# A change to a kernel

A Trainium2 kernel in Tile for eight cores. Each change is traced through the code before it is run; then its result is given, and at the end why.

## The inputs

From the reference program:

~~~python
kernel_name = 'mk_adj_preln_d2_adj_r2_8fb99b'
~~~

The reference program's inputs, by name, type and shape, before any split over the cores:

~~~text
x: bfloat16 [2048, 256]
adj: bfloat16 [2048, 2048]
L0_gnn_W_sa: bfloat16 [256, 256]
L0_gnn_a_sa: bfloat16 [1, 512]
L0_gnn_W_gcnb: bfloat16 [256, 256]
L0_gnn_b_gcnb: bfloat16 [256]
L0_gnn_Wa: bfloat16 [1, 512]
L0_gnn_ba: bfloat16 [1]
L0_gnn_Wb: bfloat16 [1, 512]
L0_gnn_bb: bfloat16 [1]
L1_gnn_weight: bfloat16 [256, 256]
L1_gnn_bias: bfloat16 [256]
L1_gnn_node_w: bfloat16 [256, 1]
L1_gnn_edge_w: bfloat16 [256, 256]
~~~

## The kernel

This version passes the check below.

~~~python
from concourse import mybir
from concourse.masks import make_identity
A = mybir.AluOpType
F = mybir.ActivationFunctionType
E = mybir.EngineType
f32 = mybir.dt.float32
bf = mybir.dt.bfloat16
X = mybir.AxisListType.X
NEG = -9000000000000000.0
def input_shard_spec():
    eight = ("core_a", "core_b", "hbm")
    return {"x": (eight, None), "adj": (eight, None)}
def kernel(tc, ins, outs):
    with tc.manual_schedule(engines={E.PE, E.DVE, E.Activation, E.Pool, E.SP}):
        emit(tc, ins, outs)
def emit(tc, ins, outs):
    nc = tc.nc
    out = outs[0]
    V, S, G, T = nc.vector, nc.scalar, nc.gpsimd, nc.tensor
    sp, ac = nc.sync, nc.scalar
    with tc.sbuf_pool(name="sb", bufs=1) as sb, tc.sbuf_pool(name="wk", bufs=2) as wk, tc.psum_pool(
        name="ps", bufs=1
    ) as ps:
        def bank(b, shape, dt, name):
            return ps.tile(list(shape), dt, name=name, offset=2048 * b)
        def late(dma, after):
            tc.add_manual_dep(
                dma.ins,
                after.ins.name,
                mybir.DependencyInfo(mybir.DependencyClass.Sync, mybir.DependencyReason.DATA),
                reason="keep the DMA engines free for the exchange",
            )
        sra = sb.tile([128, 8, 2], f32, name="sra")
        h0a = [sb.tile([128, 8, 256], bf, name=f"h0a{t}") for t in range(2)]
        hwa = sb.tile([128, 8, 516], bf, name="hwa")
        kTa = [sb.tile([128, 8, 256], bf, name=f"kTa{t}") for t in range(2)]
        supa = [sb.tile([128, 8, 129], f32, name=f"supa{t}") for t in range(2)]
        oa = [sb.tile([128, 8, 256], bf, name=f"oa{t}") for t in range(2)]
        xb = sb.tile([128, 2, 256], bf, name="xb")
        sp.dma_start(out=xb[:], in_=ins["x"][:, :].rearrange("(t p) d -> p t d", p=128))
        Wsa = sb.tile([128, 2, 256], bf, name="Wsa")
        sp.dma_start(out=Wsa[:], in_=ins["L0_gnn_W_sa"][:, :].rearrange("(k p) h -> p k h", p=128))
        rowA = sb.tile([4, 128], bf, name="rowA")
        sp.dma_start(out=rowA[:], in_=ins["L0_gnn_a_sa"][:, :].rearrange("o (r c) -> (o r) c", c=128))
        adj = sb.tile([128, 2, 2048], bf, name="adj")
        adjv = ins["adj"][:, :].rearrange("(t p) j -> p t j", p=128)
        for h in range(2):
            sp.dma_start(out=adj[:, :, h * 1024 : h * 1024 + 1024], in_=adjv[:, :, h * 1024 : h * 1024 + 1024])
        rowB = sb.tile([10, 128], bf, name="rowB")
        sp.dma_start(out=rowB[0:4, :], in_=ins["L0_gnn_Wa"][:, :].rearrange("o (r c) -> (o r) c", c=128))
        sp.dma_start(out=rowB[4:8, :], in_=ins["L0_gnn_Wb"][:, :].rearrange("o (r c) -> (o r) c", c=128))
        sp.dma_start(out=rowB[8:10, :], in_=ins["L1_gnn_node_w"][:, :].rearrange("(r c) o -> (r o) c", c=128))
        brow = sb.tile([128, 258], bf, name="brow")
        G.memset(brow[:], 0.0)
        row0 = sb.tile([128, 128], bf, name="row0")
        G.memset(row0[:], 0.0)
        G.memset(row0[0:1, :], 1.0)
        sp.dma_start(out=brow[0:1, 0:256], in_=ins["L0_gnn_b_gcnb"][:].unsqueeze(0))
        sp.dma_start(out=brow[0:1, 256:257], in_=ins["L0_gnn_ba"][:].unsqueeze(0))
        sp.dma_start(out=brow[0:1, 257:258], in_=ins["L0_gnn_bb"][:].unsqueeze(0))
        half = sb.tile([128, 2], f32, name="half")
        V.memset(half[:], -0.5)
        ones = sb.tile([128, 128], bf, name="ones")
        V.memset(ones[:], 1.0)
        onesf = sb.tile([128, 128], f32, name="onesf")
        V.memset(onesf[:], 1.0)
        tbl = sb.tile([128, 2], f32, name="tbl")
        S.activation(tbl[:], half[:], F.Exp)
        idn = sb.tile([128, 128], bf, name="idn")
        make_identity(nc, idn[:])
        cc_ctx = tc.collective(
            replica_groups=[list(range(8))],
            shared_outs=[t[:] for t in (sra, *h0a, hwa, *kTa, *supa, *oa)],
            sems=10,
        )
        with cc_ctx as cc:
            def bcast(i, dst, src):
                inc = cc.remote_dma_broadcast_einops(dst, src, remote_sem=cc.sems[i], repeat="R p f -> S p R f")
                cc.wait_inc(cc.sems[i], inc, acquire=[dst])
                return cc.last_trigger
            def spin(dst, n):
                for _ in range(n):
                    T.matmul(dst, lhsT=ones[:], rhs=ones[:, 0:1].to_broadcast([128, 512]), start=True, stop=True)
            warm = bank(0, [128, 512], f32, "warm")
            spin(warm[:], 5)
            st = sb.tile([128, 2, 6], f32, name="st")
            mv = sb.tile([128, 2, 2], f32, name="mv")
            ve = sb.tile([128, 2], f32, name="ve")
            r0 = sb.tile([128, 2], f32, name="r0")
            for t in range(2):
                V.bn_stats(st[:, t], xb[:, t])
            for t in range(2):
                V.bn_aggr(mv[:, t], st[:, t])
            V.tensor_scalar(ve[:], mv[:, :, 1], 1e-5, None, A.add)
            G.tensor_tensor(r0[:], ve[:], half[:], A.pow)
            hc = sb.tile([128, 2, 256], f32, name="hc")
            h0 = sb.tile([128, 2, 256], bf, name="h0")
            for t in range(2):
                V.tensor_scalar(hc[:, t], xb[:, t], mv[:, t, 0:1], 0.0, A.subtract, A.max)
            wtp = [bank(1 + 4 * hk, [128, 256], bf, f"wtp{hk}") for hk in range(2)]
            WsT = sb.tile([128, 2, 256], bf, name="WsT")
            for hk in range(2):
                for dk in range(2):
                    T.transpose(wtp[hk][:, dk * 128 : dk * 128 + 128], Wsa[:, dk, hk * 128 : hk * 128 + 128], idn[:])
                S.copy(WsT[:, hk], wtp[hk][:])
            ctp = bank(2, [128, 4], bf, "ctp")
            T.transpose(ctp[:], rowA[:], idn[0:4, 0:4])
            colA = sb.tile([128, 4], bf, name="colA")
            V.tensor_copy(colA[:], ctp[:])
            spin(warm[:], 1)
            wrp = bank(3, [128, 256], f32, "wrp")
            for hk in range(2):
                T.matmul(
                    wrp[:],
                    lhsT=colA[:, 2 + hk : 3 + hk].to_broadcast([128, 128]),
                    rhs=WsT[:, hk],
                    start=hk == 0,
                    stop=hk == 1,
                )
            wlp = bank(6, [128, 2], f32, "wlp")
            for dk in range(2):
                for hk in range(2):
                    T.matmul(
                        wlp[:, dk : dk + 1],
                        lhsT=WsT[:, hk, dk * 128 : dk * 128 + 128],
                        rhs=colA[:, hk : hk + 1],
                        start=hk == 0,
                        stop=hk == 1,
                    )
            adjT = sb.tile([128, 16, 256], bf, name="adjT")
            adp = []
            def adj_tr(q):
                adp.append(bank((4, 1, 6, 7)[q], [128, 4, 256], bf, f"adp{q}"))
                for jj in range(4):
                    J = 2 * (4 * (q // 2) + jj) + q % 2
                    for t in range(2):
                        T.transpose(adp[q][:, jj, t * 128 : t * 128 + 128], adj[:, t, J * 128 : J * 128 + 128], idn[:])
            S.activation(h0[:, 0], hc[:, 0], F.Copy, scale=r0[:, 0:1])
            V.tensor_scalar(h0[:, 1], hc[:, 1], r0[:, 1:2], None, A.mult)
            raw = sb.tile([128, 2], f32, name="raw")
            srm = sb.tile([128, 2], f32, name="srm")
            whi = sb.tile([128, 2], bf, name="whi")
            wlo = sb.tile([128, 2], bf, name="wlo")
            for t in range(2):
                junk = wk.tile([128, 256], f32, name="junk")
                V.tensor_tensor_reduce(junk[:], hc[:, t], wrp[:], 1.0, 0.0, A.mult, A.add, raw[:, t : t + 1])
                if t == 0:
                    V.tensor_copy(whi[:], wlp[:])
            V.tensor_tensor(wlo[:], wlp[:], whi[:], A.subtract)
            V.tensor_tensor(srm[:], raw[:], r0[:], A.mult)
            bcast(0, sra[:], srm[:])
            for t in range(2):
                bcast(1 + t, h0a[t][:], h0[:, t])
            htp = bank(2, [128, 2, 256], bf, "htp")
            for t in (1, 0):
                for k in range(2):
                    T.transpose(htp[:, k, t * 128 : t * 128 + 128], h0[:, t, k * 128 : k * 128 + 128], idn[:])
            hT = sb.tile([128, 2, 256], bf, name="hT")
            S.copy(hT[:], htp[:])
            adj_tr(0)
            slp = bank(5, [128, 256], f32, "slp")
            n = 0
            for k in range(2):
                for w in (whi, wlo):
                    T.matmul(slp[:], lhsT=w[:, k : k + 1].to_broadcast([128, 128]), rhs=hT[:, k], start=n == 0, stop=n == 3)
                    n += 1
            bjo = sb.tile([128, 2], f32, name="bjo")
            S.activation(bjo[:], srm[:], F.Exp, scale=-0.01)
            slb = sb.tile([128, 256], f32, name="slb")
            S.copy(slb[:], slp[:])
            V.tensor_copy(adjT[:, 0:4], adp[0][:])
            adj_tr(1)
            ctb = bank(0, [128, 10], bf, "ctb")
            colB = sb.tile([128, 10], bf, name="colB")
            T.transpose(ctb[:], rowB[:], idn[0:10, 0:10])
            hwp = bank(3, [128, 2, 256], f32, "hwp")
            for t in range(2):
                for k in range(2):
                    T.matmul(hwp[:, t], lhsT=hT[:, k, t * 128 : t * 128 + 128], rhs=Wsa[:, k], start=k == 0, stop=k == 1)
            slc = bank(4, [128, 2], f32, "slc")
            for t in range(2):
                n = 0
                for k in range(2):
                    for w in (whi, wlo):
                        T.matmul(
                            slc[:, t : t + 1],
                            lhsT=hT[:, k, t * 128 : t * 128 + 128],
                            rhs=w[:, k : k + 1],
                            start=n == 0,
                            stop=n == 3,
                        )
                        n += 1
            adj_tr(2)
            adj_tr(3)
            hw = sb.tile([128, 2, 258], bf, name="hw")
            for c in range(2):
                G.tensor_copy(hw[:, :, 256 + c], bjo[:])
            S.copy(adjT[:, 4:8], adp[1][:])
            S.copy(colB[:], ctb[:])
            for t in range(2):
                mark = S.activation(hw[:, t, 0:256], hwp[:, t], F.Copy, scale=bjo[:, t : t + 1])
            epb = sb.tile([128, 2], f32, name="epb")
            S.activation(epb[:], slc[:], F.Exp, scale=0.01)
            hwv = hwa[:].rearrange("p r (t f) -> p r t f", t=2)
            Wgx = sb.tile([128, 2, 258], bf, name="Wgx")
            late(sp.dma_start(out=Wgx[:, :, 0:256], in_=ins["L0_gnn_W_gcnb"][:, :].rearrange("(k p) h -> p k h", p=128)), mark)
            Ew = sb.tile([128, 2, 256], bf, name="Ew")
            sp.dma_start(out=Ew[:], in_=ins["L1_gnn_edge_w"][:, :].rearrange("(k p) h -> p k h", p=128))
            Wt = sb.tile([128, 2, 256], bf, name="Wt")
            sp.dma_start(out=Wt[:], in_=ins["L1_gnn_weight"][:, :].rearrange("(k p) h -> p k h", p=128))
            biasb = sb.tile([128, 256], bf, name="biasb")
            sp.dma_start(out=biasb[:], in_=ins["L1_gnn_bias"][:].partition_broadcast(128))
            ET = sb.tile([128, 16, 256], bf, name="ET")
            BIG = 1.0e9
            nms, zts = [], []
            def nm_g(g):
                nm = wk.tile([128, 4, 256], bf, name="nm")
                V.tensor_scalar(nm[:], adjT[:, g * 4 : g * 4 + 4], 0.0, BIG, A.is_equal, A.mult)
                nms.append(nm)
                zts.append(wk.tile([128, 4, 256], f32, name="zt", bufs=3))
            def sr_col(g, jj):
                return sra[:, 4 * (g // 2) + jj, g % 2 : g % 2 + 1]
            def z_g(g, lo, hi):
                for jj in range(lo, hi):
                    V.scalar_tensor_tensor(zts[g][:, jj], slb[:], sr_col(g, jj), nms[g][:, jj], A.add, A.max)
            zps = {}
            def z_pool_a(g, jj):
                zps[g] = wk.tile([128, 256], f32, name="zp")
                G.tensor_scalar(zps[g][:], slb[:], sr_col(g, jj), 0.0, A.add, A.max)
            def z_pool_b(g, jj):
                G.tensor_tensor(zts[g][:, jj], zps[g][:], nms[g][:, jj], A.add)
            def exp_g(g):
                S.activation(ET[:, g * 4 : g * 4 + 4], zts[g][:], F.Exp, scale=-0.99)
            agg = bank(0, [128, 512], f32, "agg")
            def t_mm(g):
                t = g % 2
                for rr in range(4):
                    r = 4 * (g // 2) + rr
                    for k in range(2):
                        T.matmul(
                            agg[:, k * 256 : k * 256 + 256],
                            lhsT=h0a[t][:, r, k * 128 : k * 128 + 128],
                            rhs=adjT[:, g * 4 + rr],
                            start=g == 0 and rr == 0 and k == 0,
                            stop=g == 3 and rr == 3 and k == 1,
                        )
            xbps = []
            def xb_bias(t):
                xbp = bank((2, 5)[t], [128, 258], f32, f"xbp{t}")
                xbps.append(xbp)
                T.matmul(xbp[:], lhsT=row0[:], rhs=brow[:], start=True, stop=False)
                for k in range(2):
                    T.matmul(
                        xbp[:, 256:258],
                        lhsT=hT[:, k, t * 128 : t * 128 + 128],
                        rhs=colB[:, 2 + k : 7 + k : 4],
                        start=False,
                        stop=False,
                    )
            nm_g(0)
            z_pool_a(1, 3)
            bcast(3, hwa[:], hw[:].rearrange("p t f -> p (t f)"))
            z_g(0, 0, 4)
            xb_bias(0)
            xb_bias(1)
            t_mm(0)
            nm_g(1)
            z_pool_b(1, 3)
            z_pool_a(2, 3)
            S.copy(adjT[:, 8:12], adp[2][:])
            exp_g(0)
            S.copy(adjT[:, 12:16], adp[3][:])
            z_g(1, 0, 3)
            t_mm(1)
            nm_g(2)
            z_pool_b(2, 3)
            z_pool_a(3, 3)
            exp_g(1)
            z_g(2, 0, 3)
            t_mm(2)
            nm_g(3)
            z_pool_b(3, 3)
            exp_g(2)
            z_g(3, 0, 3)
            t_mm(3)
            V.tensor_scalar(epb[:], epb[:], 1e-5, None, A.mult)
            TT = sb.tile([128, 2, 256], bf, name="TT")
            S.copy(TT[:], agg[:].rearrange("p (k i) -> p k i", k=2))
            exp_g(3)
            for k in range(2):
                V.tensor_copy(Wgx[:, k, 256:258], colB[:, k : 5 + k : 4])
            nmask = sb.tile([128, 2, 2048], bf, name="nmask")
            V.tensor_scalar(nmask[:, 0], adj[:, 0], 0.0, -NEG, A.is_le, A.mult)
            xh = sb.tile([128, 2, 256], f32, name="xh")
            V.tensor_scalar(xh[:], xb[:], 0.5, None, A.add)
            xa = [bank((1, 4)[t], [128, 257], f32, f"xa{t}") for t in range(2)]
            def u_mm(ti, lo, hi):
                for Q in range(lo, hi):
                    q = Q // 4
                    r, tj = 4 * (q // 2) + Q % 4, q % 2
                    T.matmul(
                        xa[ti][:],
                        lhsT=ET[:, Q, ti * 128 : ti * 128 + 128],
                        rhs=hwv[:, r, tj, 0:257],
                        start=Q == 0,
                        stop=Q == 15,
                    )
            atts, xbss, cas = [], [], []
            def xb_mm(t):
                for k in range(2):
                    T.matmul(xbps[t][:], lhsT=TT[:, k, t * 128 : t * 128 + 128], rhs=Wgx[:, k], start=False, stop=k == 1)
            u_mm(0, 0, 12)
            xb_mm(0)
            xb_mm(1)
            u_mm(0, 12, 16)
            for t in range(2):
                att = sb.tile([128, 2], f32, name=f"att{t}")
                S.activation(att[:], xbps[t][:, 256:258], F.Tanh, scale=0.5)
                atts.append(att)
            def xbs_t(t):
                att = atts[t]
                V.tensor_scalar(att[:], att[:], 0.5, 0.5, A.mult, A.add)
                xbs = sb.tile([128, 256], f32, name=f"xbs{t}")
                V.tensor_scalar(xbs[:], xbps[t][:, 0:256], att[:, 1:2], None, A.mult)
                xbss.append(xbs)
            u_mm(1, 0, 16)
            etp = bank(6, [128, 2, 256], bf, "etp")
            for hk in range(2):
                for dk in range(2):
                    T.transpose(etp[:, hk, dk * 128 : dk * 128 + 128], Ew[:, dk, hk * 128 : hk * 128 + 128], idn[:])
            EwT = sb.tile([128, 2, 256], bf, name="EwT")
            M = sb.tile([128, 2, 256], bf, name="M")
            mps = bank(7, [128, 512], f32, "mps")
            def m_mm():
                for dk in range(2):
                    for hk in range(2):
                        T.matmul(
                            mps[:, dk * 256 : dk * 256 + 256],
                            lhsT=EwT[:, hk, dk * 128 : dk * 128 + 128],
                            rhs=EwT[:, hk],
                            start=hk == 0,
                            stop=hk == 1,
                        )
            x1 = sb.tile([128, 2, 256], f32, name="x1")
            x1b = sb.tile([128, 2, 256], f32, name="x1b")
            h1 = sb.tile([128, 2, 256], bf, name="h1")
            h1T = sb.tile([128, 2, 2, 128], bf, name="h1T")
            gT = sb.tile([128, 2, 2, 128], bf, name="gT")
            sup = [sb.tile([128, 129], f32, name=f"sup{t}") for t in range(2)]
            y = sb.tile([128, 2, 256], f32, name="y")
            th = sb.tile([128, 2, 256], f32, name="th")
            st1 = sb.tile([128, 2, 6], f32, name="st1")
            mv1 = sb.tile([128, 2, 2], f32, name="mv1")
            ve1 = sb.tile([128, 2], f32, name="ve1")
            r1 = sb.tile([128, 2], f32, name="r1")
            c1 = sb.tile([128, 2, 256], f32, name="c1")
            ca = sb.tile([128, 2, 2], f32, name="ca")
            def tail_y(t):
                V.scalar_tensor_tensor(y[:, t], xa[t][:, 0:256], ca[:, t, 1:2], xbss[t][:], A.mult, A.add)
                S.activation(th[:, t], y[:, t], F.Tanh, scale=0.5)
            def tail_x(t):
                V.scalar_tensor_tensor(x1[:, t], th[:, t], 0.5, xh[:, t], A.mult, A.add)
            def tail_b(t):
                V.bn_stats(st1[:, t], x1[:, t])
            def tail_a(t):
                V.bn_aggr(mv1[:, t], st1[:, t])
            def tail_v(t):
                V.tensor_scalar(ve1[:, t : t + 1], mv1[:, t, 1:2], 1e-5, None, A.add)
                G.tensor_tensor(r1[:, t : t + 1], ve1[:, t : t + 1], half[:, 0:1], A.pow)
            def tail_m(t):
                V.tensor_scalar(c1[:, t], x1[:, t], mv1[:, t, 0:1], 0.0, A.subtract, A.max)
            def tail_h(t):
                V.tensor_scalar(h1[:, t], c1[:, t], r1[:, t : t + 1], None, A.mult)
                h1p = bank((0, 1)[t], [128, 2, 128], bf, f"h1p{t}")
                for k in range(2):
                    T.transpose(h1p[:, k], h1[:, t, k * 128 : k * 128 + 128], idn[:])
                return h1p
            def tail_t(t, h1p):
                V.tensor_copy(h1T[:, t], h1p[:])
                bcast(4 + t, kTa[t][:], h1T[:, t].rearrange("p k i -> p (k i)"))
            def tail_c(t, i):
                if i == 0:
                    V.tensor_tensor(ca[:, t, 0:1], xa[t][:, 256:257], epb[:, t : t + 1], A.add)
                elif i == 1:
                    V.reciprocal(ca[:, t, 0:1], ca[:, t, 0:1])
                else:
                    V.tensor_tensor(ca[:, t, 1:2], ca[:, t, 0:1], atts[t][:, 0:1], A.mult)
            def tail_g(t):
                gp = bank((3, 4)[t], [128, 2, 128], f32, f"gp{t}")
                for dk in range(2):
                    for k in range(2):
                        T.matmul(gp[:, dk], lhsT=M[:, k, dk * 128 : dk * 128 + 128], rhs=h1T[:, t, k], start=k == 0, stop=k == 1)
                S.activation(gT[:, t], gp[:], F.Copy, scale=-1.0)
            def tail_s(t):
                sup_p = bank(6 + t, [128, 257], f32, f"supp{t}")
                for k in range(2):
                    T.matmul(sup_p[:, 0:256], lhsT=h1T[:, t, k], rhs=Wt[:, k], start=k == 0, stop=k == 1)
                for k in range(2):
                    T.matmul(sup_p[:, 256:257], lhsT=h1T[:, t, k], rhs=colB[:, 8 + k : 9 + k], start=k == 0, stop=k == 1)
                S.copy(sup[t][:, 0:128].bitcast(bf), sup_p[:, 0:256])
                S.copy(sup[t][:, 128:129], sup_p[:, 256:257])
            xbs_t(0)
            for i in range(3):
                tail_c(0, i)
            tail_y(0)
            xbs_t(1)
            S.copy(EwT[:], etp[:])
            tail_x(0)
            idle = bank(2, [128, 512], f32, "idle")
            spin(idle[:], 3)
            m_mm()
            spin(idle[:], 1)
            tail_b(0)
            tail_c(1, 0)
            tail_a(0)
            tail_c(1, 1)
            tail_v(0)
            tail_c(1, 2)
            tail_m(0)
            tail_y(1)
            S.copy(M[:], mps[:].rearrange("p (k d) -> p k d", k=2))
            hp0 = tail_h(0)
            tail_x(1)
            tail_t(0, hp0)
            tail_b(1)
            tail_a(1)
            tail_v(1)
            tail_m(1)
            tail_g(0)
            tail_s(0)
            spin(idle[:], 2)
            V.tensor_scalar(nmask[:, 1], adj[:, 1], 0.0, -NEG, A.is_le, A.mult)
            mx = sb.tile([128, 2, 2], f32, name="mx")
            sm = sb.tile([128, 2, 3], f32, name="sm")
            na = sb.tile([128, 2], f32, name="na")
            eps, ems, Ps, pts, PTs = {}, {}, {}, {}, {}
            o_ps = {}
            def l1_e(t, c, part=range(4)):
                if part[0] == 0:
                    eps[t, c] = bank((4, 0)[t], [128, 2, 512], f32, f"ep{t}{c}")
                for i in part:
                    q, k = divmod(i, 2)
                    T.matmul(
                        eps[t, c][:, q],
                        lhsT=gT[:, t, k],
                        rhs=kTa[c][:, q * 4 : q * 4 + 4, k * 128 : k * 128 + 128],
                        start=k == 0,
                        stop=k == 1,
                    )
            def l1_max(t, c):
                em = wk.tile([128, 1024], f32, name="em")
                mk = nmask[:, t].rearrange("p (r u i) -> p r u i", u=2, i=128)[:, :, c]
                V.tensor_tensor_reduce(
                    em[:].rearrange("p (r i) -> p r i", i=128),
                    eps[t, c][:].rearrange("p q (r i) -> p (q r) i", i=128),
                    mk,
                    1.0,
                    3.0e38,
                    A.add,
                    A.min,
                    mx[:, t, c : c + 1],
                )
                ems[t, c] = em
            def l1_exp(t, c, i=0, pieces=1):
                if i == 0:
                    Ps[t, c] = wk.tile([128, 1024], bf, name="P")
                w = 1024 // pieces
                S.activation(
                    Ps[t, c][:, i * w : i * w + w],
                    ems[t, c][:, i * w : i * w + w],
                    F.Exp,
                    scale=-1.0,
                    bias=mx[:, t, c : c + 1],
                    accum_out=sm[:, t, c + i : c + i + 1],
                )
            def l1_tr(t, c, lo=0, hi=8):
                if lo == 0:
                    pts[t, c] = bank(2 + t, [128, 8, 128], bf, f"pt{t}{c}")
                for r in range(lo, hi):
                    T.transpose(pts[t, c][:, r], Ps[t, c][:, r * 128 : r * 128 + 128], idn[:])
            def l1_pt(t, c):
                PT = wk.tile([128, 8, 128], bf, name="PT")
                aT = adjT[:].rearrange("p (h u r) i -> p u h r i", h=2, u=2)[:, c, :, :, t * 128 : t * 128 + 128]
                V.tensor_tensor(
                    PT[:].rearrange("p (h r) i -> p h r i", h=2),
                    pts[t, c][:].rearrange("p (h r) i -> p h r i", h=2),
                    aT,
                    A.mult,
                )
                PTs[t, c] = [PT[:, r] for r in range(8)]
            def l1_last(t, c):
                PTs[t, c] = []
                for h in range(2):
                    pt = bank((3, 4)[h], [128, 4, 128], bf, f"ptl{h}")
                    for r in range(4):
                        T.transpose(pt[:, r], Ps[t, c][:, h * 512 + r * 128 : h * 512 + r * 128 + 128], idn[:])
                    PT = sb.tile([128, 4, 128], bf, name=f"PTl{h}")
                    V.tensor_tensor(PT[:], pt[:], adjT[:, h * 8 + c * 4 : h * 8 + c * 4 + 4, t * 128 : t * 128 + 128], A.mult)
                    PTs[t, c] += [PT[:, r] for r in range(4)]
            def l1_av(t, c):
                o_ps[t, c] = bank({(0, 0): 6, (1, 0): 7, (0, 1): 5, (1, 1): 1}[t, c], [128, 256], f32, f"ops{t}{c}")
                sv = supa[c][:, :, 0:128].bitcast(bf)
                for r in range(8):
                    T.matmul(o_ps[t, c][:], lhsT=PTs[t, c][r], rhs=sv[:, r], start=r == 0, stop=r == 7)
            lg = sb.tile([128, 2, 8], f32, name="lg")
            lm = sb.tile([128, 1], f32, name="lm")
            gm = sb.tile([1, 1], f32, name="gm")
            ngm = sb.tile([128, 1], f32, name="ngm")
            le = sb.tile([128, 16], f32, name="le")
            ls = sb.tile([128, 1], f32, name="ls")
            oe = sb.tile([128, 2], f32, name="oe")
            lr = sb.tile([128, 1], f32, name="lr")
            idf = sb.tile([128, 128], f32, name="idf")
            G.tensor_copy(idf[:], idn[:])
            wsm = sb.tile([128, 2, 6], f32, name="wsm")
            def wsl(t):
                return (wsm[:, t, a:b] for a, b in ((0, 1), (1, 3), (3, 5), (5, 6)))
            def l1_w0(t):
                m, w, ws, den = wsl(t)
                V.tensor_tensor(m, mx[:, t, 0:1], mx[:, t, 1:2], A.min)
                S.activation(w, mx[:, t], F.Exp, scale=-1.0, bias=m)
            def l1_w1(t):
                m, w, ws, den = wsl(t)
                if t == 1:
                    V.tensor_tensor(sm[:, t, 1:2], sm[:, t, 1:2], sm[:, t, 2:3], A.add)
                V.tensor_tensor(ws, w, sm[:, t, 0:2], A.mult)
            def l1_w2(t):
                m, w, ws, den = wsl(t)
                V.tensor_tensor(den, ws[:, 0:1], ws[:, 1:2], A.add)
            def l1_w3(t):
                m, w, ws, den = wsl(t)
                V.reciprocal(den, den)
            def l1_n(t):
                m, w, ws, den = wsl(t)
                V.tensor_scalar(w, w, den, na[:, t : t + 1], A.mult, A.mult)
            accs = {}
            def l1_acc(t):
                w = wsm[:, t, 1:3]
                accs[t] = wk.tile([128, 256], f32, name="acc")
                V.scalar_tensor_tensor(accs[t][:], o_ps[t, 0][:], w[:, 0:1], x1b[:, t], A.mult, A.add)
            def l1_out(t):
                w = wsm[:, t, 1:3]
                ob = wk.tile([128, 256], bf, name="ob")
                V.scalar_tensor_tensor(ob[:], o_ps[t, 1][:], w[:, 1:2], accs[t][:], A.mult, A.add)
                ov = out[:, :].rearrange("(r u p) d -> p r u d", r=8, u=2)
                bcast(8 + t, oa[t][:], ob[:])
                sp.dma_start(out=ov[:, :, t], in_=oa[t][:])
            hp1 = tail_h(1)
            tail_t(1, hp1)
            spin(idle[:], 1)
            tail_g(1)
            tail_s(1)
            spin(idle[:], 1)
            l1_e(0, 0)
            bcast(6, supa[0][:], sup[0][:])
            bcast(7, supa[1][:], sup[1][:])
            for t in range(2):
                G.tensor_tensor(x1b[:, t], x1[:, t], biasb[:], A.add)
            l1_max(0, 0)
            l1_exp(0, 0)
            l1_e(1, 0)
            l1_max(1, 0)
            l1_exp(1, 0)
            l1_e(0, 1)
            l1_max(0, 1)
            l1_exp(0, 1)
            l1_tr(0, 0)
            l1_pt(0, 0)
            l1_e(1, 1)
            l1_tr(1, 0)
            for t in range(2):
                V.tensor_copy(lg[:, t], supa[t][:, :, 128])
            V.reduce_max(lm[:], lg[:].rearrange("p t r -> p (t r)"), X)
            l1_max(1, 1)
            l1_exp(1, 1, 0, 2)
            lmp = bank(4, [1, 128], f32, "lmp")
            l1_tr(0, 1)
            T.transpose(lmp[:], lm[:], idf[:])
            l1_av(0, 0)
            l1_pt(0, 1)
            V.tensor_reduce(gm[:], lmp[:], X, A.max, negate=True)
            gmp = bank(0, [128, 1], f32, "gmp")
            l1_pt(1, 0)
            T.matmul(gmp[:], lhsT=onesf[0:1, :], rhs=gm[:], start=True, stop=True)
            l1_av(0, 1)
            l1_w0(0)
            V.tensor_copy(ngm[:], gmp[:])
            S.activation(le[:], lg[:].rearrange("p t r -> p (t r)"), F.Exp, bias=ngm[:], accum_out=ls[:])
            l1_w0(1)
            for t in range(2):
                S.activation(oe[:, t : t + 1], sup[t][:, 128:129], F.Exp, bias=ngm[:])
            l1_exp(1, 1, 1, 2)
            lsp = bank(0, [128, 1], f32, "lsp")
            T.matmul(lsp[:], lhsT=onesf[:], rhs=ls[:], start=True, stop=True)
            l1_w1(0)
            V.reciprocal(lr[:], lsp[:])
            l1_w2(0)
            V.tensor_scalar(na[:], oe[:], lr[:], None, A.mult)
            l1_w3(0)
            l1_last(1, 1)
            l1_n(0)
            l1_av(1, 0)
            l1_av(1, 1)
            l1_acc(0)
            l1_w1(1)
            l1_out(0)
            l1_w2(1)
            l1_w3(1)
            l1_n(1)
            l1_acc(1)
            l1_out(1)
~~~

## The check

Each version is built for the chip and then run in the instruction-level simulator with its race detector on. The run must end, and the outputs must be finite and agree with the reference within bounds. A version can fail by a data race, a semaphore race, a deadlock, NaN or inf, wrong values, a read of memory that it has not written, or a refusal by the build. The simulator fills memory that was never written with NaN and refuses most reads of bytes that still belong to an earlier tile. Tile gives a tile its slot at its first write; tiles of one tag take their slots in the order in which the code first writes them, while other ready work may be reordered; a deadlock over slots is found when the kernel is built.

## Change 1, to the kernel above

~~~diff
--- before.py
+++ after.py
@@ -32,7 +32,7 @@
             )
         sra = sb.tile([128, 8, 2], f32, name="sra")
         h0a = [sb.tile([128, 8, 256], bf, name=f"h0a{t}") for t in range(2)]
-        hwa = sb.tile([128, 8, 516], bf, name="hwa")
+        hwa = [sb.tile([128, 8, 258], bf, name=f"hwa{t}") for t in range(2)]
         kTa = [sb.tile([128, 8, 256], bf, name=f"kTa{t}") for t in range(2)]
         supa = [sb.tile([128, 8, 129], f32, name=f"supa{t}") for t in range(2)]
         oa = [sb.tile([128, 8, 256], bf, name=f"oa{t}") for t in range(2)]
@@ -70,8 +70,8 @@
         make_identity(nc, idn[:])
         cc_ctx = tc.collective(
             replica_groups=[list(range(8))],
-            shared_outs=[t[:] for t in (sra, *h0a, hwa, *kTa, *supa, *oa)],
-            sems=10,
+            shared_outs=[t[:] for t in (sra, *h0a, *hwa, *kTa, *supa, *oa)],
+            sems=11,
         )
         with cc_ctx as cc:
             def bcast(i, dst, src):
@@ -132,7 +132,7 @@
             def adj_tr(q):
                 adp.append(bank((4, 1, 6, 7)[q], [128, 4, 256], bf, f"adp{q}"))
                 for jj in range(4):
-                    J = 2 * (4 * (q // 2) + jj) + q % 2
+                    J = 2 * (4 * (q % 2) + jj) + q // 2
                     for t in range(2):
                         T.transpose(adp[q][:, jj, t * 128 : t * 128 + 128], adj[:, t, J * 128 : J * 128 + 128], idn[:])
             S.activation(h0[:, 0], hc[:, 0], F.Copy, scale=r0[:, 0:1])
@@ -169,14 +169,14 @@
             slb = sb.tile([128, 256], f32, name="slb")
             S.copy(slb[:], slp[:])
             V.tensor_copy(adjT[:, 0:4], adp[0][:])
+            hwp = bank(3, [128, 2, 256], f32, "hwp")
+            for t in range(2):
+                for k in range(2):
+                    T.matmul(hwp[:, t], lhsT=hT[:, k, t * 128 : t * 128 + 128], rhs=Wsa[:, k], start=k == 0, stop=k == 1)
             adj_tr(1)
             ctb = bank(0, [128, 10], bf, "ctb")
             colB = sb.tile([128, 10], bf, name="colB")
             T.transpose(ctb[:], rowB[:], idn[0:10, 0:10])
-            hwp = bank(3, [128, 2, 256], f32, "hwp")
-            for t in range(2):
-                for k in range(2):
-                    T.matmul(hwp[:, t], lhsT=hT[:, k, t * 128 : t * 128 + 128], rhs=Wsa[:, k], start=k == 0, stop=k == 1)
             slc = bank(4, [128, 2], f32, "slc")
             for t in range(2):
                 n = 0
@@ -195,13 +195,12 @@
             hw = sb.tile([128, 2, 258], bf, name="hw")
             for c in range(2):
                 G.tensor_copy(hw[:, :, 256 + c], bjo[:])
+            for t in range(2):
+                mark = S.activation(hw[:, t, 0:256], hwp[:, t], F.Copy, scale=bjo[:, t : t + 1])
+            S.copy(colB[:], ctb[:])
             S.copy(adjT[:, 4:8], adp[1][:])
-            S.copy(colB[:], ctb[:])
-            for t in range(2):
-                mark = S.activation(hw[:, t, 0:256], hwp[:, t], F.Copy, scale=bjo[:, t : t + 1])
             epb = sb.tile([128, 2], f32, name="epb")
             S.activation(epb[:], slc[:], F.Exp, scale=0.01)
-            hwv = hwa[:].rearrange("p r (t f) -> p r t f", t=2)
             Wgx = sb.tile([128, 2, 258], bf, name="Wgx")
             late(sp.dma_start(out=Wgx[:, :, 0:256], in_=ins["L0_gnn_W_gcnb"][:, :].rearrange("(k p) h -> p k h", p=128)), mark)
             Ew = sb.tile([128, 2, 256], bf, name="Ew")
@@ -219,7 +218,7 @@
                 nms.append(nm)
                 zts.append(wk.tile([128, 4, 256], f32, name="zt", bufs=3))
             def sr_col(g, jj):
-                return sra[:, 4 * (g // 2) + jj, g % 2 : g % 2 + 1]
+                return sra[:, 4 * (g % 2) + jj, g // 2 : g // 2 + 1]
             def z_g(g, lo, hi):
                 for jj in range(lo, hi):
                     V.scalar_tensor_tensor(zts[g][:, jj], slb[:], sr_col(g, jj), nms[g][:, jj], A.add, A.max)
@@ -229,21 +228,25 @@
                 G.tensor_scalar(zps[g][:], slb[:], sr_col(g, jj), 0.0, A.add, A.max)
             def z_pool_b(g, jj):
                 G.tensor_tensor(zts[g][:, jj], zps[g][:], nms[g][:, jj], A.add)
-            def exp_g(g):
-                S.activation(ET[:, g * 4 : g * 4 + 4], zts[g][:], F.Exp, scale=-0.99)
-            agg = bank(0, [128, 512], f32, "agg")
-            def t_mm(g):
-                t = g % 2
+            def exp_g(g, lo=0, hi=4):
+                S.activation(ET[:, g * 4 + lo : g * 4 + hi], zts[g][:, lo:hi], F.Exp, scale=-0.99)
+            agg = [None, None]
+            TT = sb.tile([128, 2, 256], bf, name="TT")
+            def t_mm(ti, g):
+                t = g // 2
+                if g == 0:
+                    agg[ti] = bank((0, 3)[ti], [128, 2, 128], f32, f"agg{ti}")
                 for rr in range(4):
-                    r = 4 * (g // 2) + rr
                     for k in range(2):
                         T.matmul(
-                            agg[:, k * 256 : k * 256 + 256],
-                            lhsT=h0a[t][:, r, k * 128 : k * 128 + 128],
-                            rhs=adjT[:, g * 4 + rr],
+                            agg[ti][:, k],
+                            lhsT=h0a[t][:, 4 * (g % 2) + rr, k * 128 : k * 128 + 128],
+                            rhs=adjT[:, g * 4 + rr, ti * 128 : ti * 128 + 128],
                             start=g == 0 and rr == 0 and k == 0,
                             stop=g == 3 and rr == 3 and k == 1,
                         )
+            def t_ev(ti):
+                S.copy(TT[:, :, ti * 128 : ti * 128 + 128], agg[ti][:])
             xbps = []
             def xb_bias(t):
                 xbp = bank((2, 5)[t], [128, 258], f32, f"xbp{t}")
@@ -257,63 +260,75 @@
                         start=False,
                         stop=False,
                     )
+            xa = [None, None]
+            def u_mm(ti, g):
+                if g == 0:
+                    xa[ti] = bank((1, 4)[ti], [128, 257], f32, f"xa{ti}")
+                for rr in range(4):
+                    T.matmul(
+                        xa[ti][:],
+                        lhsT=ET[:, g * 4 + rr, ti * 128 : ti * 128 + 128],
+                        rhs=hwa[g // 2][:, 4 * (g % 2) + rr, 0:257],
+                        start=g == 0 and rr == 0,
+                        stop=g == 3 and rr == 3,
+                    )
+            def xb_mm(t):
+                for k in range(2):
+                    T.matmul(xbps[t][:], lhsT=TT[:, k, t * 128 : t * 128 + 128], rhs=Wgx[:, k], start=False, stop=k == 1)
             nm_g(0)
             z_pool_a(1, 3)
-            bcast(3, hwa[:], hw[:].rearrange("p t f -> p (t f)"))
-            z_g(0, 0, 4)
+            for t in range(2):
+                bcast(3 + 7 * t, hwa[t][:], hw[:, t])
+            z_g(0, 0, 3)
+            nm_g(1)
+            z_g(0, 3, 4)
             xb_bias(0)
             xb_bias(1)
-            t_mm(0)
-            nm_g(1)
+            t_mm(0, 0)
+            t_mm(0, 1)
             z_pool_b(1, 3)
             z_pool_a(2, 3)
             S.copy(adjT[:, 8:12], adp[2][:])
             exp_g(0)
             S.copy(adjT[:, 12:16], adp[3][:])
-            z_g(1, 0, 3)
-            t_mm(1)
+            z_g(1, 0, 2)
             nm_g(2)
+            z_g(1, 2, 3)
+            t_mm(1, 0)
+            t_mm(1, 1)
             z_pool_b(2, 3)
             z_pool_a(3, 3)
             exp_g(1)
-            z_g(2, 0, 3)
-            t_mm(2)
+            z_g(2, 0, 2)
             nm_g(3)
+            z_g(2, 2, 3)
+            t_mm(0, 2)
+            t_mm(0, 3)
             z_pool_b(3, 3)
             exp_g(2)
             z_g(3, 0, 3)
-            t_mm(3)
+            t_ev(0)
+            u_mm(0, 0)
+            u_mm(0, 1)
+            exp_g(3, 0, 2)
+            exp_g(3, 2, 4)
             V.tensor_scalar(epb[:], epb[:], 1e-5, None, A.mult)
-            TT = sb.tile([128, 2, 256], bf, name="TT")
-            S.copy(TT[:], agg[:].rearrange("p (k i) -> p k i", k=2))
-            exp_g(3)
             for k in range(2):
                 V.tensor_copy(Wgx[:, k, 256:258], colB[:, k : 5 + k : 4])
             nmask = sb.tile([128, 2, 2048], bf, name="nmask")
             V.tensor_scalar(nmask[:, 0], adj[:, 0], 0.0, -NEG, A.is_le, A.mult)
             xh = sb.tile([128, 2, 256], f32, name="xh")
             V.tensor_scalar(xh[:], xb[:], 0.5, None, A.add)
-            xa = [bank((1, 4)[t], [128, 257], f32, f"xa{t}") for t in range(2)]
-            def u_mm(ti, lo, hi):
-                for Q in range(lo, hi):
-                    q = Q // 4
-                    r, tj = 4 * (q // 2) + Q % 4, q % 2
-                    T.matmul(
-                        xa[ti][:],
-                        lhsT=ET[:, Q, ti * 128 : ti * 128 + 128],
-                        rhs=hwv[:, r, tj, 0:257],
-                        start=Q == 0,
-                        stop=Q == 15,
-                    )
-            atts, xbss, cas = [], [], []
-            def xb_mm(t):
-                for k in range(2):
-                    T.matmul(xbps[t][:], lhsT=TT[:, k, t * 128 : t * 128 + 128], rhs=Wgx[:, k], start=False, stop=k == 1)
-            u_mm(0, 0, 12)
+            t_mm(1, 2)
+            u_mm(0, 2)
             xb_mm(0)
+            t_mm(1, 3)
+            u_mm(0, 3)
+            for g in range(4):
+                u_mm(1, g)
             xb_mm(1)
-            u_mm(0, 12, 16)
-            for t in range(2):
+            atts, xbss = [], []
+            def att_t(t):
                 att = sb.tile([128, 2], f32, name=f"att{t}")
                 S.activation(att[:], xbps[t][:, 256:258], F.Tanh, scale=0.5)
                 atts.append(att)
@@ -323,7 +338,6 @@
                 xbs = sb.tile([128, 256], f32, name=f"xbs{t}")
                 V.tensor_scalar(xbs[:], xbps[t][:, 0:256], att[:, 1:2], None, A.mult)
                 xbss.append(xbs)
-            u_mm(1, 0, 16)
             etp = bank(6, [128, 2, 256], bf, "etp")
             for hk in range(2):
                 for dk in range(2):
@@ -399,11 +413,14 @@
                     T.matmul(sup_p[:, 256:257], lhsT=h1T[:, t, k], rhs=colB[:, 8 + k : 9 + k], start=k == 0, stop=k == 1)
                 S.copy(sup[t][:, 0:128].bitcast(bf), sup_p[:, 0:256])
                 S.copy(sup[t][:, 128:129], sup_p[:, 256:257])
+                S.copy(lgo[:, t : t + 1], sup_p[:, 256:257])
+            lgo = sb.tile([128, 2], f32, name="lgo")
+            att_t(0)
+            t_ev(1)
             xbs_t(0)
             for i in range(3):
                 tail_c(0, i)
             tail_y(0)
-            xbs_t(1)
             S.copy(EwT[:], etp[:])
             tail_x(0)
             idle = bank(2, [128, 512], f32, "idle")
@@ -411,17 +428,18 @@
             m_mm()
             spin(idle[:], 1)
             tail_b(0)
-            tail_c(1, 0)
             tail_a(0)
-            tail_c(1, 1)
             tail_v(0)
-            tail_c(1, 2)
             tail_m(0)
+            att_t(1)
+            xbs_t(1)
+            hp0 = tail_h(0)
+            for i in range(3):
+                tail_c(1, i)
+            tail_t(0, hp0)
             tail_y(1)
             S.copy(M[:], mps[:].rearrange("p (k d) -> p k d", k=2))
-            hp0 = tail_h(0)
             tail_x(1)
-            tail_t(0, hp0)
             tail_b(1)
             tail_a(1)
             tail_v(1)
@@ -431,7 +449,8 @@
             spin(idle[:], 2)
             V.tensor_scalar(nmask[:, 1], adj[:, 1], 0.0, -NEG, A.is_le, A.mult)
             mx = sb.tile([128, 2, 2], f32, name="mx")
-            sm = sb.tile([128, 2, 3], f32, name="sm")
+            sm = sb.tile([128, 2, 2], f32, name="sm")
+            sm2 = sb.tile([128, 1], f32, name="sm2")
             na = sb.tile([128, 2], f32, name="na")
             eps, ems, Ps, pts, PTs = {}, {}, {}, {}, {}
             o_ps = {}
@@ -448,7 +467,7 @@
                         stop=k == 1,
                     )
             def l1_max(t, c):
-                em = wk.tile([128, 1024], f32, name="em")
+                em = wk.tile([128, 1024], f32, name="em", bufs=4)
                 mk = nmask[:, t].rearrange("p (r u i) -> p r u i", u=2, i=128)[:, :, c]
                 V.tensor_tensor_reduce(
                     em[:].rearrange("p (r i) -> p r i", i=128),
@@ -463,7 +482,7 @@
                 ems[t, c] = em
             def l1_exp(t, c, i=0, pieces=1):
                 if i == 0:
-                    Ps[t, c] = wk.tile([128, 1024], bf, name="P")
+                    Ps[t, c] = wk.tile([128, 1024], bf, name="P", bufs=4)
                 w = 1024 // pieces
                 S.activation(
                     Ps[t, c][:, i * w : i * w + w],
@@ -471,7 +490,7 @@
                     F.Exp,
                     scale=-1.0,
                     bias=mx[:, t, c : c + 1],
-                    accum_out=sm[:, t, c + i : c + i + 1],
+                    accum_out=sm2[:] if i else sm[:, t, c : c + 1],
                 )
             def l1_tr(t, c, lo=0, hi=8):
                 if lo == 0:
@@ -479,14 +498,8 @@
                 for r in range(lo, hi):
                     T.transpose(pts[t, c][:, r], Ps[t, c][:, r * 128 : r * 128 + 128], idn[:])
             def l1_pt(t, c):
-                PT = wk.tile([128, 8, 128], bf, name="PT")
-                aT = adjT[:].rearrange("p (h u r) i -> p u h r i", h=2, u=2)[:, c, :, :, t * 128 : t * 128 + 128]
-                V.tensor_tensor(
-                    PT[:].rearrange("p (h r) i -> p h r i", h=2),
-                    pts[t, c][:].rearrange("p (h r) i -> p h r i", h=2),
-                    aT,
-                    A.mult,
-                )
+                PT = wk.tile([128, 8, 128], bf, name="PT", bufs=4)
+                V.tensor_tensor(PT[:], pts[t, c][:], adjT[:, c * 8 : c * 8 + 8, t * 128 : t * 128 + 128], A.mult)
                 PTs[t, c] = [PT[:, r] for r in range(8)]
             def l1_last(t, c):
                 PTs[t, c] = []
@@ -495,12 +508,14 @@
                     for r in range(4):
                         T.transpose(pt[:, r], Ps[t, c][:, h * 512 + r * 128 : h * 512 + r * 128 + 128], idn[:])
                     PT = sb.tile([128, 4, 128], bf, name=f"PTl{h}")
-                    V.tensor_tensor(PT[:], pt[:], adjT[:, h * 8 + c * 4 : h * 8 + c * 4 + 4, t * 128 : t * 128 + 128], A.mult)
+                    V.tensor_tensor(PT[:], pt[:], adjT[:, c * 8 + h * 4 : c * 8 + h * 4 + 4, t * 128 : t * 128 + 128], A.mult)
                     PTs[t, c] += [PT[:, r] for r in range(4)]
-            def l1_av(t, c):
-                o_ps[t, c] = bank({(0, 0): 6, (1, 0): 7, (0, 1): 5, (1, 1): 1}[t, c], [128, 256], f32, f"ops{t}{c}")
+                    yield
+            def l1_av(t, c, lo=0, hi=8):
+                if lo == 0:
+                    o_ps[t, c] = bank({(0, 0): 6, (1, 0): 7, (0, 1): 5, (1, 1): 1}[t, c], [128, 256], f32, f"ops{t}{c}")
                 sv = supa[c][:, :, 0:128].bitcast(bf)
-                for r in range(8):
+                for r in range(lo, hi):
                     T.matmul(o_ps[t, c][:], lhsT=PTs[t, c][r], rhs=sv[:, r], start=r == 0, stop=r == 7)
             lg = sb.tile([128, 2, 8], f32, name="lg")
             lm = sb.tile([128, 1], f32, name="lm")
@@ -512,34 +527,20 @@
             lr = sb.tile([128, 1], f32, name="lr")
             idf = sb.tile([128, 128], f32, name="idf")
             G.tensor_copy(idf[:], idn[:])
-            wsm = sb.tile([128, 2, 6], f32, name="wsm")
-            def wsl(t):
-                return (wsm[:, t, a:b] for a, b in ((0, 1), (1, 3), (3, 5), (5, 6)))
-            def l1_w0(t):
-                m, w, ws, den = wsl(t)
-                V.tensor_tensor(m, mx[:, t, 0:1], mx[:, t, 1:2], A.min)
-                S.activation(w, mx[:, t], F.Exp, scale=-1.0, bias=m)
-            def l1_w1(t):
-                m, w, ws, den = wsl(t)
-                if t == 1:
-                    V.tensor_tensor(sm[:, t, 1:2], sm[:, t, 1:2], sm[:, t, 2:3], A.add)
-                V.tensor_tensor(ws, w, sm[:, t, 0:2], A.mult)
-            def l1_w2(t):
-                m, w, ws, den = wsl(t)
-                V.tensor_tensor(den, ws[:, 0:1], ws[:, 1:2], A.add)
-            def l1_w3(t):
-                m, w, ws, den = wsl(t)
-                V.reciprocal(den, den)
-            def l1_n(t):
-                m, w, ws, den = wsl(t)
-                V.tensor_scalar(w, w, den, na[:, t : t + 1], A.mult, A.mult)
+            mm = sb.tile([128, 2], f32, name="mm")
+            dm = sb.tile([128, 2, 2], f32, name="dm")
+            wm = sb.tile([128, 2, 2], f32, name="wm")
+            wsu = sb.tile([128, 2, 2], f32, name="wsu")
+            den = sb.tile([128, 2], f32, name="den")
+            rdn = sb.tile([128, 2], f32, name="rdn")
+            wf = sb.tile([128, 2, 2], f32, name="wf")
             accs = {}
             def l1_acc(t):
-                w = wsm[:, t, 1:3]
+                w = wf[:, t]
                 accs[t] = wk.tile([128, 256], f32, name="acc")
                 V.scalar_tensor_tensor(accs[t][:], o_ps[t, 0][:], w[:, 0:1], x1b[:, t], A.mult, A.add)
             def l1_out(t):
-                w = wsm[:, t, 1:3]
+                w = wf[:, t]
                 ob = wk.tile([128, 256], bf, name="ob")
                 V.scalar_tensor_tensor(ob[:], o_ps[t, 1][:], w[:, 1:2], accs[t][:], A.mult, A.add)
                 ov = out[:, :].rearrange("(r u p) d -> p r u d", r=8, u=2)
@@ -573,39 +574,40 @@
             V.reduce_max(lm[:], lg[:].rearrange("p t r -> p (t r)"), X)
             l1_max(1, 1)
             l1_exp(1, 1, 0, 2)
+            l1_exp(1, 1, 1, 2)
             lmp = bank(4, [1, 128], f32, "lmp")
-            l1_tr(0, 1)
             T.transpose(lmp[:], lm[:], idf[:])
             l1_av(0, 0)
+            V.tensor_reduce(gm[:], lmp[:], X, A.max, negate=True)
+            l1_tr(0, 1)
+            l1_pt(1, 0)
+            gmp = bank(0, [128, 1], f32, "gmp")
+            T.matmul(gmp[:], lhsT=onesf[0:1, :], rhs=gm[:], start=True, stop=True)
+            V.tensor_tensor(mm[:], mx[:, :, 0], mx[:, :, 1], A.min)
             l1_pt(0, 1)
-            V.tensor_reduce(gm[:], lmp[:], X, A.max, negate=True)
-            gmp = bank(0, [128, 1], f32, "gmp")
-            l1_pt(1, 0)
-            T.matmul(gmp[:], lhsT=onesf[0:1, :], rhs=gm[:], start=True, stop=True)
-            l1_av(0, 1)
-            l1_w0(0)
+            V.tensor_tensor(dm[:], mx[:], mm[:].unsqueeze(2).to_broadcast([128, 2, 2]), A.subtract)
+            S.activation(wm[:], dm[:], F.Exp, scale=-1.0)
             V.tensor_copy(ngm[:], gmp[:])
             S.activation(le[:], lg[:].rearrange("p t r -> p (t r)"), F.Exp, bias=ngm[:], accum_out=ls[:])
-            l1_w0(1)
-            for t in range(2):
-                S.activation(oe[:, t : t + 1], sup[t][:, 128:129], F.Exp, bias=ngm[:])
-            l1_exp(1, 1, 1, 2)
+            S.activation(oe[:], lgo[:], F.Exp, bias=ngm[:])
+            last = l1_last(1, 1)
+            next(last)
+            l1_av(1, 0)
+            next(last)
             lsp = bank(0, [128, 1], f32, "lsp")
             T.matmul(lsp[:], lhsT=onesf[:], rhs=ls[:], start=True, stop=True)
-            l1_w1(0)
+            l1_av(0, 1)
+            l1_av(1, 1)
+            V.tensor_tensor(sm[:, 1, 1:2], sm[:, 1, 1:2], sm2[:], A.add)
             V.reciprocal(lr[:], lsp[:])
-            l1_w2(0)
-            V.tensor_scalar(na[:], oe[:], lr[:], None, A.mult)
-            l1_w3(0)
-            l1_last(1, 1)
-            l1_n(0)
-            l1_av(1, 0)
-            l1_av(1, 1)
+            V.tensor_tensor(wsu[:], wm[:], sm[:], A.mult)
+            V.tensor_tensor(den[:], wsu[:, :, 0], wsu[:, :, 1], A.add)
+            V.reciprocal(den[:], den[:])
+            V.tensor_tensor(rdn[:], den[:], oe[:], A.mult)
+            V.scalar_tensor_tensor(
+                wf[:], wm[:], lr[:], rdn[:].unsqueeze(2).to_broadcast([128, 2, 2]), A.mult, A.mult
+            )
             l1_acc(0)
-            l1_w1(1)
+            l1_acc(1)
             l1_out(0)
-            l1_w2(1)
-            l1_w3(1)
-            l1_n(1)
-            l1_acc(1)
             l1_out(1)
~~~

### Trace

1. The hunks, in order.
- `hwa` becomes two tiles [128,8,258] bf16; `shared_outs` follows; `sems` goes from 10 to 11.
- `adj_tr` and `sr_col` change their index formulas.
- `hwp` (bank 3) moves ahead of `adj_tr(1)`; the ScalarE copies are reordered; `hwv` goes.
- `exp_g` takes a range. `agg` becomes two tiles in banks 0 and 3, with `t_ev` writing halves of `TT`. `u_mm` runs per group, with `xa` in banks 1 and 4.
- `bcast(3 + 7 * t, ...)` uses semaphores 3 and 10. The `nm_g`, `z_g`, `t_mm`, `u_mm` and `xb_mm` sequence is reordered.
- `att_t` is split out; `lgo` is added in `tail_s`; tail order changes.
- `sm` shrinks to [128,2,2], `sm2` is new; `em`, `P` and `PT` get bufs=4.
- `l1_pt` and `l1_last` take new `adjT` slices; `l1_last` becomes a generator; `l1_av` takes a range.
- The `wsm` helpers become `mm`, `dm`, `wm`, `wsu`, `den`, `rdn`, `wf`; the final sequence is reordered.

2. Do all users of the block order agree? Now `J = 2 * (4 * (q % 2) + jj) + q // 2`. For q=0, J=0,2,4,6; q=1 gives 8,10,12,14; q=2 gives 1,3,5,7; q=3 ends at 15. So `adjT` row 4q+jj is core 4(q%2)+jj, tile q//2, which is row 8·tile+core. `sr_col` reads `sra[:, 4*(g%2)+jj, g//2]`; `t_mm` takes `h0a[g//2]` at 4(g%2)+rr; `u_mm` takes `hwa[g//2]` at the same core. At g=2, rr=1, all mean core 1, tile 1. `l1_pt` takes rows c*8 to c*8+8 against P blocks in core order; `l1_last` takes c*8+4h onward. All agree.

3. Semaphores: indices used are 0, 1, 2, 3, 10, 4, 5, 6, 7, 8, 9, each once, so eleven fit `sems=11` and no wait shares a count. Does each `hw[:, t]` have its bytes? Columns 0:256 come from the ScalarE activation, 256 and 257 from `G.tensor_copy`, all issued before the broadcast. The receiver `hwa[t]` is [128,8,258], written once and acquired by its wait; columns 0:257 are read.

4. PSUM accumulation in `agg[ti][:, k]`: `start` is true only at g=0, rr=0, k=0, so could k=1 add onto old data? The Trainium skill's PSUM page says the starting matmul clears the bits of the whole 2 KiB bank, so the first k=1 matmul overwrites its columns 128:256. No second start falls in bank 0 before `t_ev(0)`, nor in bank 3 before `t_ev(1)`. Each group's last matmul is g=3, and `t_ev` follows it.

5. Bank handovers up to the tail. Bank 3: `wrp` is read by VectorE before `hwp`; `hwp` is read by the two `hw` activations before `agg1`; `t_ev(1)` precedes `gp0`. Bank 0: `ctb` is read by `S.copy(colB[:], ctb[:])` before `agg0`; `t_ev(0)` precedes `h1p0`. Bank 1: `adp1` is copied to `adjT` before `xa0`. Bank 4: `slc` is read by the `epb` exponential before `xa1`. The `adjT[:, 8:12]` copy precedes `nm_g(2)`, and the 12:16 copy precedes `nm_g(3)`.

6. Rotating tags. `nm` has two slots: `nm_g(2)` takes slot 0 after all four columns of `z_g(0)`; `nm_g(3)` takes slot 1, whose readers are `z_g(1, 0..3)` and the earlier-issued `z_pool_b(1,3)`. `zt` has three: group 3's first writer, `z_pool_b(3,3)`, waits for `exp_g(0)`, already issued on ScalarE. `zp`'s third tile needs `z_pool_b(1,3)`, which stands before it on Pool. Could Pool and ScalarE lock? `exp_g(0)` needs only VectorE's `z_g(0)`, which needs `sra` and `adjT[:, 0:8]`, both produced earlier; so no cycle.

7. Middle ordering. PE's `xb_mm(0)` needs `TT` columns 0:128 from `t_ev(0)`, issued after `exp_g(2)`; that needs `t_mm(0,3)`, earlier on PE. `xb_mm(1)` needs `t_ev(1)`, which sits behind `att_t(0)`; that needs `xb_mm(0)`, also earlier on PE. PE's `u_mm(0,3)` needs `exp_g(3,2,4)`, ahead of `att_t(0)` on ScalarE. Is `TT` complete per read? Each read names only its own half, written by its own `t_ev`.

8. Tail. `idle` in bank 2 waits for `att_t(0)` and `xbs_t(0)`, issued before it. `att_t(1)` precedes `xbs_t(1)`, which precedes `tail_c(1, i)`, so `atts[1]` is affine-corrected before `tail_c(1,2)` uses it. `xbss[1]` exists at `tail_y(1)`. `lgo` is bound before the first call of `tail_s`, and each column is written there from PSUM column 256. `cas` has no reader. `tail_h(0)` moves up, but needs only `c1` and `r1`.

9. Layer-1 banks. `lmp` (bank 4) follows `l1_max(0,1)`'s read of `ep01`; `pt01` (bank 2) follows `l1_pt(0,0)`; `gmp` (bank 0) follows `l1_max(1,1)`; `ptl0` (bank 3) follows `l1_pt(1,0)`; `ptl1` (bank 4) follows the `gm` reduce; `lsp` follows the `ngm` copy. Generator: the first `next` runs h=0 and appends four entries, the second appends four more before its yield. `l1_av(1,1)` comes after both, so eight entries exist. PE's `l1_tr(0,1)` stands before `gmp` and does not depend on VectorE's later `l1_pt(0,1)`, so VectorE finds its input.

10. The weights. Both pieces of `l1_exp(1,1)` are issued before `l1_last`; piece 0 accumulates to `sm[:,1,1:2]`, piece 1 to `sm2`, added before `wsu`. All four `mx` entries exist when `mm` is formed. exp(-(mx-mm)) equals the former exp(-mx+m); `wf` = wm·lr·(oe/den) equals the former w·den·oe·lr. Shapes are [128,2,2] with broadcasts of [128,2], all SBUF. `oe` with bias `ngm` follows the `ngm` copy. The leftover `na` is neither written nor read.

11. Space: growth is 8 KiB for `em`, 4 for `P`, 4 for `PT`. The large tiles sum to roughly 160 KiB against about 208 usable, far from the limit.

12. Nothing found leads to a failure. The riskiest new access is the half-`TT` read by `xb_mm(1)`; `t_ev(1)`, issued after `att_t(0)` and before any ScalarE work depending on it, closes it without a cycle. The forecast is a pass, with residual doubt over the extra broadcast's handling by the unseen builder.

Verdict before the run: it passes the check (chance of passing: 87 in 100).

### Result

The version read memory that it had not written, or went out of bounds.

~~~text
concourse.bass_interp.WorkerFailure: Worker process crashed during simulation: 1 (exit code 1), 2 (exit code 1), 3 (exit code 1), 4 (exit code 1), 5 (exit code 1), 6 (exit code 1), 7 (exit code 1), 8 (exit code 1)
Worker 1 raised RuntimeError: Attempt to read data for sbuf tensor TT_303 (id: 55) accessed memory that's uninitialized
(The other workers' errors are in this exception's `raised`, and on stderr.)
~~~

## Trying a fix

The message names SBUF tile `TT_303` and a read of bytes never written. `t_ev(0)` writes only columns 0:128 of each half k, and `xb_mm(0)` reads those. `xb_mm(1)` reads 128:256, but it stands directly after the `u_mm(1, g)` loop, while `t_ev(1)`, their only writer, is emitted later, behind `att_t(0)`. Tile takes dependencies in emission order, so the read gets no wait on that write; the write waits for the read instead. The change set this off by splitting the single `TT` copy and emitting `t_ev(1)` behind its reader. The write must come after `t_mm(1, 3)` and before `xb_mm(1)`. Moving `t_ev(1)` up leaves the TensorE order alone. The other moved producers, `t_ev(0)`, the `exp_g` ranges and the `adjT` copies, precede their readers.

~~~diff
--- before.py
+++ after.py
@@ -327,4 +327,5 @@
             for g in range(4):
                 u_mm(1, g)
+            t_ev(1)
             xb_mm(1)
             atts, xbss = [], []
@@ -417,5 +418,4 @@
             lgo = sb.tile([128, 2], f32, name="lgo")
             att_t(0)
-            t_ev(1)
             xbs_t(0)
             for i in range(3):
~~~

`xb_mm(1)` now waits for the write of its half of `TT`. On ScalarE `t_ev(1)` stands ahead of `att_t(0)` and waits only for `t_mm(1, 3)`, whose TensorE predecessors need `exp_g(2)` and `t_ev(0)`, both issued earlier, so no cycle forms. No tile, semaphore or byte is added, and bank 3 is still read before `gp0`. The later layer-1 code, which the crash may have hidden, is the remaining doubt. Chance of passing: 90 in 100.

The patched version passed the check.

The pass confirms that writing `t_ev(1)` before `xb_mm(1)` cures the fault, and that no second one lay hidden in layer 1 under this check; the patched version was not run on a chip. The wait it adds is the one the read needs. It gives up the change's ScalarE order, in which `att_t(0)` stood ahead of `t_ev(1)`. Moving `xb_mm(1)` below `t_ev(1)` would keep that order, but was not run.

## Why change 1 failed

The deciding rule is Tile's tracking of each tile's accesses in the order in which the code is traced: a read gets no wait for a write traced after it. In the kernel before the change, the single `S.copy(TT[:], ...)` stood before both `xb_mm` calls and protected both halves. A chip would be harmed: the matmul would take whatever those SBUF bytes held, so `xbps[1]` would be wrong (not run).

The trace in hindsight. Step 7 went wrong. It says "`xb_mm(1)` needs `t_ev(1)`, which sits behind `att_t(0)`" and treats that need as a wait. It compared the engines' queues for a cycle but never asked which line is written first. The printed diff showed it: `xb_mm(1)` stands directly after the `u_mm(1, g)` loop, while `att_t(0)` and `t_ev(1)` were added further down, after `tail_s`. Its close, "written by its own `t_ev`", names a writer without its place.

Step 12 picked exactly this access as the riskiest and closed it with the same unread order, "issued after `att_t(0)` and before any ScalarE work depending on it". Step 5's "`t_ev(1)` precedes `gp0`" holds in the failing version and in the patched version.

To carry over. When a single write of a tile is split into per-half writes and the calls are moved, place each half's writer and first reader in the code's order: a read traced before its writer gets no wait for it.
